# A change to a kernel

A Trainium2 kernel in raw Bass. Each change is traced through the code before it is run; then its result is given, and at the end why.

## The inputs

The reference program's inputs, by name, type and shape:

~~~text
x: float32 [2, 1024, 2048]
ctx_4096: float32 [2, 2048, 2048]
g_xattn: float32 [1]
g_ffn: float32 [1]
L0_xattn_x1_scale: float32 [1]
L0_xattn_x1_zp: float32 [1]
L0_xattn_x2_scale: float32 [1]
L0_xattn_x2_zp: float32 [1]
L0_ffn_U: float32 [2048, 512]
L0_ffn_S: float32 [512]
L0_ffn_V: float32 [2048, 512]
~~~

## The kernel

This version passes the check below. Parts that the changes do not touch are left out, as marked.

~~~python
import concourse.bass as bass
from concourse import mybir
from contextlib import ExitStack
def gated_block_program(nc, x, ctx_in, params, U_t, S, V, out):
    f32, bf16, f16 = mybir.dt.float32, mybir.dt.bfloat16, mybir.dt.float16
    i32, u8 = mybir.dt.int32, mybir.dt.uint8
    ALU, ACT, AX = mybir.AluOpType, mybir.ActivationFunctionType, mybir.AxisListType
    P = 128
    NB, SEQ, D = x.shape
    RANK = V.shape[1]
    KT = D // P
    RT = RANK // P
    W = 512
    HW = 1024
    NQ = D // W
    TB = SEQ // P
    NT = NB * TB
    CK = 2
    CQ = KT // CK
    CB = NQ * CQ
    R = 4
    G = 3
    NST = 10
    CG = 4
    GW = P // CG
    H_PE = (5,)
    X_PE = TB - 1
# ... lines 28 to 31 left out
    OFFSET_PAIR = 2.0 ** 73 * (1.0 + 200.0 / 2.0 ** 16)
# ... lines 33 to 41 left out
    with es:
        def sb(name, shape, dt):
            return es.enter_context(nc.sbuf_tensor(name, shape, dt))
        def sem(name):
            return es.enter_context(nc.semaphore(name))
        q2 = sb("q2", [P, NQ, KT, W], f16)
        v_hl = sb("v_hl", [P, KT, 2, W], f16)
# ... lines 49 to 52 left out
        qT = sb("qT", [P, 2, KT, P], f16)
        xn = sb("xn", [P, HW], f32)
        xs = sb("xs", [P, 2, 2, HW], f16)
        xT = sb("xT", [P, 2, 2, KT // 2, P], f16)
        hbuf = sb("hbuf", [P, 2, 2 * RT, P], f16)
        stage = sb("stage", [P, 2, CK, W], f32)
        u8r = sb("u8r", [P, NU8, CK * W], u8)
        ident = sb("ident", [P, P], f16)
        ones_f = sb("ones_f", [P, P], f32)
        ones = sb("ones", [P, P], f16)
        ones_part = sb("ones_part", [P, P], f16)
# ... lines 64 to 81 left out
        flat2 = lambda a: a.rearrange("p a w -> p (a w)")
        v_room = v_hl[:, :, :, :].rearrange("p k a w -> p k (a w)").bitcast(f32)
        q2_room = q2[:, :, :, :].rearrange("p n k w -> p n (k w)").bitcast(f32)\
            .rearrange("p n (s a w) -> p n s a w", s=4, a=CK)
        stages = [v_room[:, CK * i:CK * i + CK, :] for i in range(8)] + [stage[:, i, :, :] for i in range(2)]
        xT_q = lambda g: xT[:, g, :, :, :].rearrange("p a k w -> p (a k) w")
        q_in = {0: qT[:, 1, :, :], 1: xT_q(0), 2: xT_q(1)}
        qT_of = lambda t: q_in[t] if t < G else qT[:, (t + 1) % 2, :, :]
# ... lines 90 to 92 left out
        u_homes = [(qn[:, :].bitcast(f32), flat2(qT[:, 1, :, :]).bitcast(f32)),
                   (flat2(v_raw[:, 3 * NQ:3 * NQ + 2, :]), flat2(v_raw[:, 3 * NQ + 2:KT, :])),
                   (flat2(stage[:, 0, :, :]), flat2(stage[:, 1, :, :])),
                   (flat2(u8r[:, 0:4, :]).bitcast(f32), flat2(u8r[:, 4:8, :]).bitcast(f32))]
# ... lines 97 to 109 left out
        v_in = [sem(f"v_in{i}") for i in range(CQ)]
        u_in = [sem(f"u_in{n}") for n in range(NQ)]
        qT_in = sem("qT_in")
        xT_in = [sem(f"xT_in{g}") for g in range(2)]
        hT_in = sem("hT_in")
        hT_written = sem("hT_written")
        hT_copied = sem("hT_copied")
# ... lines 117 to 122 stand in the diff
        tanh_ready = sem("tanh_ready")
        small = sem("small")
        ratio_ready = sem("ratio_ready")
        centre_ready = sem("centre_ready")
        const_ready = sem("const_ready")
        smax_ready = sem("smax_ready")
        ctx_u8 = sem("ctx_u8")
        q2_act = sem("q2_act")
        q2_pool = sem("q2_pool")
        colsum_done = sem("colsum_done")
        parts_hi = sem("parts_hi")
        parts_lo = sem("parts_lo")
        colsum_summed = sem("colsum_summed")
# ... lines 136 to 146 left out
        t_read = sem("t_read")
        x1_row = sem("x1_row")
        x1_pre = sem("x1_pre")
        s1_done = sem("s1_done")
        x1_ready = sem("x1_ready")
# ... lines 152 to 167 left out
        split_lo = sem("split_lo")
        xt = lambda t: ring[:, t % R, :]
        xq = lambda t, n: ring[:, t % R, n * W:(n + 1) * W]
        MIXED = [(6, 0), (6, 1), (7, 0), (6, 2), (6, 3), (7, 1), (7, 2), (7, 3)]
        unit = lambda t, n: G * n + t if t < G else 6 * NQ + MIXED.index((t, n)) if t in (6, 7) else NQ * t + n
        part_count = lambda t, h=1: 2 * t + h + 1 if t < G else 2 * G + t - G + 1
        ON_ACT = (6, 7, 8, 10, 12, 14, 16, 18, 20, 22, 24, 26, 28, 30)
# ... lines 175 to 180 stand in the diff
        x_dma = lambda u: u + 1 - (u > X_PE)
        x_bank = lambda g, half: bank[(2 * g + half) % 3]
        h_dma = lambda u: u + 1 - sum(v <= u for v in H_PE)
        y_bank = lambda i: bank[5 + i % 3]
        part_hi = lambda n: corr[:, n * W:n * W + W // 2].bitcast(f16)
        part_lo = lambda n: corr[:, n * W + W // 2:(n + 1) * W].bitcast(f16)
        chunk = lambda c: (c // CB, c % CB // CQ, c % CQ)
        q2_chunk = lambda c: flat2(q2[:, c % CB // CQ, CK * (c % CQ):CK * (c % CQ) + CK, :])
        q2_low = lambda c: q2_chunk(c).bitcast(u8).rearrange("p (w b) -> p w b", b=2)[:, :, 0]
        KORD = [[12, 13, 14, 15, 8, 9, 10, 11], [0, 1, 2, 3, 4, 5, 6, 7]]
        VORD = [k // 2 for g in KORD for k in g[::2]]
        VP = KT // 2
        GROUPS = ((0, 1), (1, NQ + 1))
        xhalf = lambda t, g: ring[:, t % R, (1 - g) * HW:(2 - g) * HW]
        S1_END = lambda t: unit(t, NQ - 1) + 1
# ... lines 196 to 200 left out
        pair = lambda a: a.rearrange("p (a w) -> p a w", a=CK)
# ... lines 202 to 212 left out
        XN_CHUNK = CB + ORDER.index("xn")
        QN_CHUNK, CORR_CHUNK = used["qn"], max(used["corr0"], used["corr1"])
        LANDED = {c: 16 * sum(SPOT[i][1] is SPOT[c][1] for i in range(c + 1)) for c in range(2 * CB)}
        NEXT = {SPOT[c][2]: c for c in range(CB, 2 * CB) if SPOT[c][2] is not None}
        block = es.enter_context(nc.Block())
        @block.gpsimd
        def _(pool):
            def fill(n):
# ... lines 221 to 227 stand in the diff
            def op2(c):
                b, n, i = chunk(c)
                pool.wait_ge(ctx_u8, u8_count(c))
                pool.wait_ge(s1_done, unit(TB * b - 1, n) + 1)
                nc.gpsimd.tensor_scalar(q2_chunk(c), u8r[:, c % NU8, :], OFFSET, 1.0, ALU.add, ALU.mult)\
                    .then_inc(q2_pool, 1)
            def pre_row(t):
                pool.wait_ge(q_u8, part_count(t))
# ... lines 236 to 242 stand in the diff
            nc.gpsimd.memset(ones_f[:, :], 1.0).then_inc(setup_ready, 1)
            nc.gpsimd.memset(ones[:, :], 1.0).then_inc(setup_ready, 1)
            nc.gpsimd.memset(C_EPS, EPS).then_inc(setup_ready, 1)
            pool.wait_ge(setup_ready, 4)
            nc.gpsimd.affine_select(out=ident[:, :], in_=ident[:, :], compare_op=ALU.not_equal, fill=1.0,
                                    base=0, pattern=[[-1, P]], channel_multiplier=1).then_inc(ident_ready, 1)
            nc.gpsimd.memset(ones_part[:, :], 16.0 / GW).then_inc(setup_ready, 1)
            fill(0)
            fill(1)
# ... lines 252 to 264 stand in the diff
                pre(t, NQ - 1)
            for t in range(G, NT):
                if t == TB:
                    for c in range(CB, 2 * CB):
                        op2(c)
                if t not in (6, 7):
                    pre_row(t)
                    for n in range(NQ):
                        pre(t, n)
                elif t == 6:
# ... lines 275 to 279 left out
        def _(sp):
# ... lines 281 to 284 left out
            def load_chunk(c):
# ... lines 286 to 288 left out
                elif c >= NST:
                    sp.wait_ge(q2_pool, pool_count(c - NST))
                sp.dma_start(SPOT[c][0], ctx_k[b, :, CK * i:CK * i + CK, n * W:(n + 1) * W]).then_inc(SPOT[c][1], 16)
            def load_v(j):
                sp.dma_start(v_raw[:, 2 * j:2 * j + 2, :], V_k[:, 2 * j:2 * j + 2, :]).then_inc(v_in[j], 16)
            def q_transpose(t):
                sp.wait_ge(qn_ready, part_count(t))
                if t > G:
                    sp.wait_ge(s1_done, S1_END(t - 2 if t > G + 1 else 0))
                if t in (TB, TB + 1):
                    sp.wait_ge(y_done, NQ * (6 if t == TB else 8))
                sp.dma_start_transpose(qT_of(t), qn[:, :]).then_inc(qT_in, 16)
            def x_transpose_half(u, g):
# ... lines 302 to 305 left out
                else:
                    sp.wait_ge(s1_done, S1_END(G - 1))
                sp.dma_start_transpose(xT[:, g, :, :, :].rearrange("p a k w -> p (a k) w"),
                                       flat2(xs[:, g, :, :])).then_inc(xT_in[g], 16)
            def x_transpose(u):
                x_transpose_half(u, 0)
                x_transpose_half(u, 1)
            def h_transpose(u):
# ... lines 314 to 319 left out
                elif u >= 1:
# ... lines 321 to 332 left out
            def turn(u, h=True, x=None, x_last=None):
                store(u, 0)
                store(u, 1)
                if x is not None:
                    x_transpose(x)
# ... lines 338 to 345 left out
                if x_last is not None:
                    x_transpose(x_last)
# ... lines 348 to 350 left out
            def u_load(n):
# ... lines 352 to 354 left out
                elif n == 1:
                    sp.wait_ge(split_lo, 2)
                elif n == 2:
# ... lines 358 to 371 left out
                load_x(2, n)
            for c in range(3, 9):
                load_chunk(c)
            sp.dma_start(s_all, S.rearrange("(o a) -> o a", o=1).to_broadcast([P, RANK])).then_inc(s_in, 16)
            for c in range(9, 12):
                load_chunk(c)
            for n in range(NQ):
# ... lines 379 to 391 stand in the diff
            x_transpose(2)
            store(0, 0)
            h_transpose(1)
            store(0, 1)
            load_x(4, 0)
            load_x(4, 1)
            store(0, 2)
# ... lines 399 to 401 left out
            x_transpose(3)
            q_transpose(4)
            turn(1)
            q_transpose(5)
            turn(2)
            x_transpose(4)
            for n in range(NQ):
                store(3, n)
            q_transpose(6)
# ... lines 411 to 415 left out
            q_transpose(7)
            x_transpose(6)
# ... lines 418 to 423 left out
            q_transpose(8)
            h_transpose(7)
            turn(6, False)
            q_transpose(9)
            turn(7, False)
            q_transpose(10)
            x_transpose(8)
            x_transpose(9)
            h_transpose(8)
            for u in range(TB, NT - 2):
                if u + 3 < NT:
                    q_transpose(u + 3)
                x_transpose(u + 2)
# ... lines 437 to 444 left out
        def _(pe):
            def q_pieces(t, h):
# ... lines 447 to 450 left out
                for k in range(8):
                    mm = nc.tensor.transpose(dst[:, k * P:(k + 1) * P], qn[:, (8 * h + k) * P:(8 * h + k + 1) * P],
                                             ident[:, :])
                mm.then_inc(t_written, 1)
            def need_chunk(c):
                if c in ON_ACT:
                    pe.wait_ge(q2_act, act_count(c))
                else:
                    pe.wait_ge(q2_pool, pool_count(c))
            def colsum(b, n, k0=0, k1=KT):
                if k0 == 0 and b == 0 and n >= 2:
                    pe.wait_ge(corr_ready, n - 1)
                if k0 == 0 and b > 0:
                    if n < NQ - 1:
                        pe.wait_ge(x1_ready, S1_END(TB - 1))
                    else:
                        pe.wait_ge(h_hi, TB - 1)
                        pe.wait_ge(h_lo, TB - 1)
# ... lines 469 to 489 stand in the diff
                if k0 == 0:
                    if t < G:
                        if n == 0:
                            pe.wait_ge(t_read, 2 * t + 1)
                        if n >= 2:
                            pe.wait_ge(x1_ready, unit(t, n - 2) + 1)
                    else:
                        if n == 0:
                            pe.wait_ge(qT_in, 16 * (t - G + 1))
                        if i < NQ * G + 3:
                            pe.wait_ge(x1_ready, unit(i - NQ * G, 2) + 1)
                        else:
                            pe.wait_ge(x1_ready, i - 2)
                        if t == TB and n == 0:
                            pe.wait_ge(corr_ready, 2 * NQ - 1)
                for k in range(k0, k1):
                    if t < G and n == 0 and k == KT // 2:
                        pe.wait_ge(t_read, 2 * t + 2)
                    mm = nc.tensor.matmul(unit_bank(t, n)[:, :], qT_of(t)[:, k, :], q2[:, n, k, :],
                                          start=(k == 0), stop=(k == KT - 1))
                if k1 == KT:
                    mm.then_inc(s1_done, 1)
            def s1(t):
                for n in range(NQ):
                    s1_part(t, n)
            def mm3(u):
                if u == 0:
                    pe.wait_ge(corr_ready, NQ - 1)
                elif u == 1:
                    pe.wait_ge(x1_ready, unit(0, NQ - 1) + 1)
# ... lines 520 to 523 left out
                if u - 2 in H_PE:
                    pe.wait_ge(hT_copied, H_PE.index(u - 2) + 1)
                if u == TB:
                    pe.wait_ge(corr_ready, 2 * NQ)
                for g in range(2):
# ... lines 529 to 532 left out
                    for a, k in enumerate(KORD[g]):
                        if u == 0 and a % 2 == 0:
                            pe.wait_ge(split_hi, VORD.index(k // 2) + 1)
# ... lines 536 to 538 left out
                    for a, k in enumerate(KORD[g]):
                        if u == 0 and a % 2 == 0:
                            pe.wait_ge(split_lo, VORD.index(k // 2) + 1)
                        mm = nc.tensor.matmul(h_bank(u)[:, :], xT[:, g, 0, k % 8, :], v_hl[:, k, 1, :],
                                              start=False, stop=(g == 1 and a == 7))
                    mm.then_inc(mm3_half, 1)
            def x_pieces(g):
                pe.wait_ge(xs_hi, 2 * X_PE + g + 1)
                pe.wait_ge(xs_lo, 2 * X_PE + g + 1)
                for half in range(2):
                    if 2 * g + half < 3:
                        pe.wait_ge(x1_ready, S1_END(TB - 1) - (2, 1, 0)[2 * g + half])
# ... lines 551 to 553 left out
                    for k in range(8):
                        mm = nc.tensor.transpose(dst[:, k * P:(k + 1) * P], xs[:, g, half, k * P:(k + 1) * P], ident[:, :])
                    mm.then_inc(xT_written, 1)
            def h_pieces(u):
# ... lines 558 to 560 left out
                for k in range(2 * RT):
                    mm = nc.tensor.transpose(dst[:, k * P:(k + 1) * P], hs[:, k, :], ident[:, :])
                mm.then_inc(hT_written, 1)
            def mm4(u):
                if u in H_PE:
                    pe.wait_ge(hT_copied, H_PE.index(u) + 1)
                else:
                    pe.wait_ge(hT_in, 16 * h_dma(u))
                for n in range(NQ):
                    i = NQ * u + n
                    if i < 2:
                        pe.wait_ge(x1_ready, unit(1 + i, NQ - 1) + 1)
                    elif i == 2:
                        pe.wait_ge(corr_ready, NQ)
                        pe.wait_ge(norm_ready, 2)
                    else:
                        pe.wait_ge(y_ready, i - 2)
                    if u == 0:
# ... lines 579 to 585 stand in the diff
                            o = h * W // 2
                            if h == 1:
                                pe.wait_ge(y_ready, i - 1)
                            dst, w = y_bank(i + h)[:, o:o + W // 2], u_hl[:, n, :, :, o:o + W // 2]
                            for r in range(RT):
                                nc.tensor.matmul(dst, t_hi[:, r, :], w[:, r, 0, :], start=(r == 0), stop=False)
                                nc.tensor.matmul(dst, t_lo[:, r, :], w[:, r, 0, :], start=False, stop=False)
                            for r in range(RT):
                                mm = nc.tensor.matmul(dst, t_hi[:, r, :], w[:, r, 1, :], start=False, stop=(r == RT - 1))
                            mm.then_inc(y_done, 1)
# ... lines 596 to 599 left out
                    for r in range(RT):
                        if u == 0:
                            pe.wait_ge(split_lo, VP + RT * n + r + 1)
                        mm = nc.tensor.matmul(y_bank(i)[:, :], t_hi[:, r, :], u_hl[:, n, r, 1, :],
                                              start=False, stop=(r == RT - 1))
                    mm.then_inc(y_done, 1)
            def norm_sums(g):
                c0, c1 = 8 * g, 8 * g + 8
                pe.wait_ge(sq_done, c1)
                if g == 0:
                    pe.wait_ge(corr_ready, NQ - 1)
                    dst = bank[3][:, c0:c1]
                else:
                    pe.wait_ge(corr_ready, NQ)
                    dst = bank[7][:, c0:c1]
# ... lines 615 to 651 stand in the diff
            mm4(0)
            mm3(2)
            mm4(1)
            mm3(3)
            s1(4)
            mm4(2)
            s1(5)
            mm4(3)
            mm3(4)
            for i, (t, n) in enumerate(MIXED):
                if i == 2:
                    mm3(5)
                s1_part(t, n)
# ... lines 665 to 667 left out
            x_pieces(0)
            mm4(5)
            x_pieces(1)
            mm3(7)
            mm4(6)
            for n in range(NQ - 1):
                colsum(1, n)
# ... lines 675 to 681 stand in the diff
            mm3(8)
            s1(10)
            for u in range(TB, NT - 1):
                mm3(u + 1)
                mm4(u)
                if u + 3 < NT:
                    s1(u + 3)
            mm4(NT - 1)
        @block.scalar
        def _(act):
# ... lines 692 to 698 stand in the diff
                if c >= CB + NU8:
                    act.wait_ge(q2_pool, pool_count(c - NU8))
                nc.scalar.activation(u8r[:, c % NU8, :], flat2(SPOT[c][0]), ACT.Identity,
                                     bias=P_Z2, scale=C_R2).then_inc(ctx_u8, 1)
            def refill(c):
                b, n, i = chunk(c)
                if SPOT[c][2] is not None:
                    act.wait_ge(ctx_u8, u8_count(SPOT[c][2]))
                act.dma_start(SPOT[c][0], ctx_k[b, :, CK * i:CK * i + CK, n * W:(n + 1) * W]).then_inc(SPOT[c][1], 16)
# ... lines 708 to 712 left out
            def op2(t):
                if t < G:
# ... lines 715 to 726 left out
            def qT_half(t, h):
                act.wait_ge(t_written, 2 * t + h + 1)
                nc.scalar.activation(qT_of(t)[:, 8 * h:8 * h + 8, :].rearrange("p k w -> p (k w)"),
                                     bank[4 + 2 * (t % 2) + h][:, :].bitcast(f16), ACT.Copy).then_inc(t_read, 1)
# ... lines 731 to 740 left out
            def x_hi_half(u, g):
                scale, bias = ln2[:, u % 2, 8:9], ln2[:, u % 2, 9:10]
# ... lines 743 to 745 left out
                elif u > 0:
                    act.wait_ge(xT_in[g], 16 * x_dma(u - 1))
                nc.scalar.activation(xs[:, g, 0, :], xhalf(u, g), ACT.Identity, bias=bias, scale=scale).then_inc(xs_hi, 1)
            def x_hi(u):
                x_hi_half(u, 0)
                x_hi_half(u, 1)
            def hid_hi(u):
                act.wait_ge(mm3_half, 2 * u + 2)
                if u - 1 in H_PE:
                    act.wait_ge(hT_written, H_PE.index(u - 1) + 1)
                elif u > 0:
                    act.wait_ge(hT_in, 16 * h_dma(u - 1))
                else:
                    act.wait_ge(s1_done, S1_END(G - 1))
                nc.scalar.activation(hs[:, 0:RT, :].rearrange("p k w -> p (k w)"), h_bank(u)[:, :], ACT.Copy, scale=HS)\
                    .then_inc(h_hi, 1)
            def hT_copy(u):
                act.wait_ge(hT_written, H_PE.index(u) + 1)
# ... lines 764 to 784 stand in the diff
            def square(i, src):
                if squares[0]:
                    act.wait_ge(sq_done, squares[0])
                squares[0] += 1
                nc.scalar.activation(junk, src, ACT.Square, accum_out=ssq[:, i:i + 1]).then_inc(sq_done, 1)
            def v_square(j):
                act.wait_ge(v_in[j], 16)
                square(j, v_raw[:, 2 * j:2 * j + 2, :].rearrange("p k w -> p (k w)"))
# ... lines 793 to 796 left out
            def v_high(i):
                act.wait_ge(norm_ready, 1)
                k = slice(2 * VORD[i], 2 * VORD[i] + 2)
# ... lines 800 to 802 left out
                nc.scalar.activation(v_hl[:, k, 0, :], v_raw[:, k, :], ACT.Copy, scale=wsc[:, 3, 0:1])\
                    .then_inc(split_hi, 1)
            def u_high(n):
                act.wait_ge(norm_ready, 2)
                act.wait_ge(split_lo, VP + RT * (0, 0, 0, 2)[n])
                for r in range(RT):
                    nc.scalar.activation(u_hl[:, n, r, 0, :], u_raw(n, r), ACT.Copy, scale=us_scale[:, n, r:r + 1])\
# ... lines 810 to 822 left out
            op2(1)
            qT_half(1, 0)
            root1(2)
            qT_half(1, 1)
            op1(6)
            op1(7)
            op2(2)
# ... lines 830 to 852 stand in the diff
            x_hi(0)
            for i in range(VP):
                v_high(i)
            root2(1)
            u_squares(2)
            x_hi_half(1, 0)
            u_squares(0)
            x_hi_half(1, 1)
            u_squares(3)
            u_squares(1)
            root2(2)
# ... lines 864 to 873 left out
            x_hi(3)
# ... lines 875 to 884 left out
            x_hi(4)
# ... lines 886 to 899 left out
            act.wait_ge(qT_in, 16 * (7 - G + 1))
            refill(CB + ORDER.index("qn"))
            hid_hi(5)
            stream(8, 10)
            act.wait_ge(x1_pre, S1_END(TB - 1))
            refill(CB + ORDER.index("corr0"))
            refill(CB + ORDER.index("corr1"))
            stream(10, 12)
            root2(6)
            x_hi(6)
# ... lines 910 to 913 left out
            act.wait_ge(s1_done, S1_END(TB - 1))
            for i in range(4):
                refill(CB + ORDER.index(f"room{i}"))
            hT_copy(5)
            x_hi_half(7, 1)
            stream(17, 22)
            hid_hi(6)
            stream(22, 26)
            root1(8)
            stream(26, 30)
            op2(8)
            hid_hi(7)
# ... lines 926 to 936 stand in the diff
            root2(8)
            x_hi(8)
            root2(9)
            x_hi(9)
            hid_hi(8)
            for u in range(TB, NT - 1):
                if u + 2 < NT:
                    root2(u + 2)
                    x_hi(u + 2)
# ... lines 946 to 950 left out
        def _(dve):
            ts, stt, tt = nc.vector.tensor_scalar, nc.vector.scalar_tensor_tensor, nc.vector.tensor_tensor
# ... lines 953 to 960 left out
            def ratios():
# ... lines 962 to 966 left out
                step(ts(C_C, C_C, MAGIC, None, ALU.subtract))
                step(ts(C_C2, P_Z2, 0.0, -OFFSET, ALU.mult, ALU.add))
                ts(C_NC, C_C, -1.0, None, ALU.mult).then_inc(centre_ready, 1)
                dve.wait_ge(centre_ready, 1)
            def constants():
                step(tt(C_F, P_Z, C_C, ALU.subtract))
                dve.wait_ge(tanh_ready, 1)
                step(ts(C_A, C_TG1, P_S1, P_S2, ALU.mult, ALU.mult))
                step(ts(C_AF, C_F, C_A, -1.0, ALU.mult, ALU.mult))
                ts(C_AFF, C_AF1, -float(D), C_F2, ALU.mult, ALU.mult).then_inc(const_ready, 1)
                dve.wait_ge(const_ready, 1)
            def largest_s():
# ... lines 979 to 981 left out
                ts(C_SMAX, C_SMIN, -1.0, C_SMAX, ALU.mult, ALU.max).then_inc(smax_ready, 1)
                dve.wait_ge(smax_ready, 1)
# ... lines 984 to 988 left out
            def variance1(t):
# ... lines 990 to 993 left out
                early(ts(neg, mean, -1.0, None, ALU.mult))
                early(ts(half_var, var, EPS, -0.5, ALU.add, ALU.mult))
            def quantise(t):
                neg, root, half_var, y, ratio, a, scale, bias = [ln1[:, t % 2, i:i + 1] for i in range(2, 10)]
                dve.wait_ge(root1_ready, t + 1)
                step(nc.vector.reciprocal(y, root))
                early(ts(ratio, y, C_R1, None, ALU.mult))
                step(ts(a, half_var, y, y, ALU.mult, ALU.mult))
                step(ts(scale, a, 1.5, ratio, ALU.add, ALU.mult))
                step(ts(bias, neg, scale, P_Z1, ALU.mult, ALU.add))
                if 0 < t <= G:
                    dve.wait_ge(t_written, 2 * t)
                elif t > G:
                    dve.wait_ge(qT_in, 16 * (t - G))
                if t == R:
                    dve.wait_ge(split_lo, VP + RT)
                if t == TB:
                    dve.wait_ge(ctx_u8, u8_count(QN_CHUNK))
                if t < G:
                    for h in range(2):
                        ts(x_u8[:, h * HW:(h + 1) * HW], ring[:, t % R, h * HW:(h + 1) * HW], scale, bias,
                           ALU.mult, ALU.add).then_inc(q_u8, 1)
                else:
                    ts(x_u8, xt(t), scale, bias, ALU.mult, ALU.add).then_inc(q_u8, 1)
            def row_correction(t):
                dve.wait_ge(qn_ready, part_count(t))
                if t >= R:
                    dve.wait_ge(x1_row, t - R + 1)
                if t < G:
                    ins = ts(bvec[:, t % R, 1:2], r1p[:, t % R, 0:1], r1p[:, t % R, 1:2], C_AF2, ALU.add, ALU.mult)
                else:
# ... lines 1025 to 1035 stand in the diff
                    x1_unit(t, n)
            def variance2(u):
                mean, var, neg, _, half_var = [ln2[:, u % 2, i:i + 1] for i in range(5)]
                dve.wait_ge(st2_ready, S1_END(u))
                if u >= 2:
                    dve.wait_ge(xs_hi, 2 * (u - 1))
                nc.vector.bn_aggr(ln2[:, u % 2, 0:2], st2[:, u % R, :, :]).then_inc(var2_ready, 1)
                dve.wait_ge(var2_ready, u + 1)
                early(ts(neg, mean, -1.0, None, ALU.mult))
                early(ts(half_var, var, EPS, -0.5, ALU.add, ALU.mult))
            def scale2(u):
                neg, root, half_var, y, scaled, a, scale, bias = [ln2[:, u % 2, i:i + 1] for i in range(2, 10)]
                dve.wait_ge(root2_ready, u + 1)
                step(nc.vector.reciprocal(y, root))
                early(ts(scaled, y, XS, None, ALU.mult))
                step(ts(a, half_var, y, y, ALU.mult, ALU.mult))
                step(ts(scale, a, 1.5, scaled, ALU.add, ALU.mult))
                ts(bias, neg, scale, None, ALU.mult).then_inc(ln2_ready, 1)
# ... lines 1054 to 1056 left out
            def x_lo_half(u, g):
                mean, scale = ln2[:, u % 2, 0:1], ln2[:, u % 2, 8:9]
                if 2 * u + g > 0:
                    dve.wait_ge(xs_lo, 2 * u + g)
                if u == 6 and g == 0:
                    dve.wait_ge(ctx_u8, u8_count(XN_CHUNK))
                ts(xn[:, :], xhalf(u, g), mean, scale, ALU.subtract, ALU.mult).then_inc(xn_ready, 1)
                dve.wait_ge(xn_ready, 2 * u + g + 1)
                dve.wait_ge(xs_hi, 2 * u + g + 1)
                tt(xs[:, g, 1, :], xn[:, :], xs[:, g, 0, :], ALU.subtract).then_inc(xs_lo, 1)
# ... lines 1067 to 1070 left out
                for half in range(2):
                    dve.wait_ge(xT_written, 2 * g + half + 1)
                    dve.wait_ge(mm3_half, 2 * (X_PE - 1) + g + 1)
                    nc.vector.tensor_copy(xT[:, g, half, :, :].rearrange("p k w -> p (k w)"),
                                          x_bank(g, half)[:, :].bitcast(f16)).then_inc(xT_copied, 1)
            def hid_lo(u):
                dve.wait_ge(h_hi, u + 1)
# ... lines 1078 to 1086 stand in the diff
                    for h in range(2):
                        o = h * W // 2
                        dve.wait_ge(y_done, i + 1 + h)
                        stt(xq(u, n)[:, o:o + W // 2], y_bank(i + h)[:, o:o + W // 2], cy[:, n:n + 1],
                            xq(u, n)[:, o:o + W // 2], ALU.mult, ALU.add).then_inc(y_ready, 1)
                    return
                dve.wait_ge(y_done, i + 1)
                stt(xq(u, n), y_bank(i)[:, :], cy[:, n:n + 1], xq(u, n), ALU.mult, ALU.add).then_inc(y_ready, 1)
# ... lines 1095 to 1097 left out
            def norm_sum_up(g):
                w0, w1 = GROUPS[g]
                dve.wait_ge(norm_sum, g + 1)
                if g == 0:
                    sums = bank[3][:, 0:8]
                else:
                    sums = bank[7][:, 8:16].rearrange("p (n a) -> p n a", a=2)
                nc.vector.tensor_reduce(wsc[:, 0, w0:w1], sums, AX.X, ALU.add).then_inc(norm_total, 1)
            def norm(g):
                w0, w1 = GROUPS[g]
                root, power, scale = [wsc[:, i, w0:w1] for i in range(1, 4)]
                dve.wait_ge(norm_root, g + 1)
                step(ts(root, root, C_SMAX if g else 1.0, 1e-30, ALU.mult, ALU.max))
                step(ts(power.bitcast(i32), root.bitcast(i32), 0x7F800000, None, ALU.bitwise_and))
                step(nc.vector.reciprocal(scale, power))
                step(ts(scale, scale, WS, None, ALU.mult))
                if g == 0:
                    step(ts(C_TV, power, 1.0 / (XS * HS * WS * WS), None, ALU.mult))
                    ts(C_TV, C_TV, C_TG2, None, ALU.mult).then_inc(norm_ready, 1)
                else:
                    step(ts(cy[:, :], power, C_TV, None, ALU.mult))
                    for n in range(NQ):
                        ins = ts(us_scale[:, n, :], s_col, wsc[:, 3, 1 + n:2 + n], None, ALU.mult)
                    ins.then_inc(norm_ready, 1)
                dve.wait_ge(norm_ready, g + 1)
            def v_low(i):
                k = slice(2 * VORD[i], 2 * VORD[i] + 2)
                dve.wait_ge(split_hi, i + 1)
                stt(v_hl[:, k, 1, :], v_raw[:, k, :], wsc[:, 3, 0:1], v_hl[:, k, 0, :], ALU.mult, ALU.subtract)\
                    .then_inc(split_lo, 1)
            def u_low(n):
                for r in range(RT):
# ... lines 1130 to 1135 stand in the diff
            quantise(0)
            sums1(1)
            variance1(1)
            quantise(1)
            sums1(2)
            variance1(2)
            quantise(2)
            constants()
            row_correction(0)
            row_correction(1)
# ... lines 1146 to 1166 stand in the diff
            v_low(0)
            variance2(1)
            v_low(1)
            scale2(1)
            for i in range(2, 4):
                v_low(i)
            x_lo_half(1, 0)
            for i in range(4, VP):
                v_low(i)
            x_lo_half(1, 1)
            variance2(2)
            norm_sum_up(1)
            scale2(2)
            norm(1)
# ... lines 1181 to 1204 left out
            x1_unit(4, 0)
            sums1(5)
            variance1(5)
            x1_unit(4, 1)
# ... lines 1209 to 1238 left out
            x1_unit(7, 0)
# ... lines 1240 to 1242 left out
            x1_unit(7, 1)
# ... lines 1244 to 1260 left out
            xT_copy(1)
            quantise(8)
            hid_lo(7)
            row_correction(8)
            y_unit(6, 0)
            y_unit(6, 1)
            sums1(9)
# ... lines 1268 to 1276 stand in the diff
            row_correction(9)
# ... lines 1278 to 1284 stand in the diff
            row_correction(10)
            x1_units(8, (1, 2, 3))
            stats2(8)
            x_lo(8)
            x1_units(9, range(NQ))
            stats2(9)
            x_lo(9)
# ... lines 1292 to 1294 left out
            x1_unit(10, 2)
            for u in range(TB, NT):
                if u + 2 < NT:
                    x1_unit(u + 2, 3)
# ... lines 1299 to 1308 left out
                if u + 3 < NT:
# ... lines 1310 to 1312 left out
                    x1_unit(u + 3, 2)
# ... lines 1314 to 1322 left out
    S = _np.asarray(inputs['L0_ffn_S'])
# ... lines 1324 to 1337 left out
~~~

## The check

Each version is built for the chip and then run in the instruction-level simulator with its race detector on. The run must end, and the outputs must be finite and agree with the reference within bounds. A version can fail by a data race, a semaphore race, a deadlock, NaN or inf, wrong values, a read of memory that it has not written, or a refusal by the build. The simulator fills memory that was never written with NaN and refuses most reads of bytes that still belong to an earlier tile.

## Change 1, to the kernel above

~~~diff
--- before.py
+++ after.py
@@ -117,6 +117,7 @@
         xT_written = sem("xT_written")
         xT_copied = sem("xT_copied")
         q2_filled = sem("q2_filled")
+        q2_filled_dve = sem("q2_filled_dve")
         y_stored = [[sem(f"y_stored{i}_{n}") for n in range(NQ)] for i in range(R)]
         setup_ready = sem("setup_ready")
         ident_ready = sem("ident_ready")
@@ -175,6 +176,7 @@
         act_count = lambda c: sum(i <= c for i in ON_ACT)
         pool_count = lambda c: c + 1 - act_count(c)
         u8_count = lambda c: c - CB + 1
+        POOL_FILLS = (0, 1, 3)
         unit_bank = lambda t, n: bank[4 * (n % 2) + t] if t < G else bank[(unit(t, n) - NQ * G) % 3]
         colsum_bank = lambda b, n: bank[4 * (n % 2) + 3] if b == 0 else bank[n]
         h_bank = lambda u: bank[3 + u % 2]
@@ -221,7 +223,10 @@
                 nc.gpsimd.memset(flat2(q2[:, n, :, :]).bitcast(f32), OFFSET_PAIR).then_inc(q2_filled, 1)
             def op1(c):
                 pool.wait_ge(SPOT[c][1], LANDED[c])
-                pool.wait_ge(q2_filled, c // CQ + 1)
+                if c // CQ in POOL_FILLS:
+                    pool.wait_ge(q2_filled, POOL_FILLS.index(c // CQ) + 1)
+                else:
+                    pool.wait_ge(q2_filled_dve, 1)
                 if c == 0:
                     pool.wait_ge(centre_ready, 1)
                 nc.gpsimd.tensor_scalar(q2_low(c), flat2(SPOT[c][0]), C_R2, P_Z2, ALU.mult, ALU.add).then_inc(q2_pool, 1)
@@ -236,7 +241,10 @@
                 pool.wait_ge(row_ready, t + 1)
                 nc.gpsimd.tensor_scalar(xt(t), xt(t), bvec[:, t % R, 1:2], 1.0, ALU.add, ALU.mult).then_inc(x1_row, 1)
             def pre(t, n):
-                pool.wait_ge(x1_row, t + 1)
+                if t < G:
+                    pool.wait_ge(x1_ready, unit(t, n) + 1)
+                else:
+                    pool.wait_ge(x1_row, t + 1)
                 pool.wait_ge(corr_ready, NQ * (t // TB) + n + 1)
                 nc.gpsimd.tensor_tensor(xq(t, n), xq(t, n), corr[:, n * W:(n + 1) * W], ALU.add).then_inc(x1_pre, 1)
             nc.gpsimd.memset(ident[:, :], 0.0).then_inc(setup_ready, 1)
@@ -252,13 +260,13 @@
             for c in range(CQ):
                 if c not in ON_ACT:
                     op1(c)
-            fill(2)
-            fill(3)
             for n in range(NQ - 1):
                 for i, c in enumerate(range(CQ * (n + 1) + 1, CQ * (n + 2), 2)):
                     op1(c)
                     if n == 0 and i < G:
                         pre_row(i)
+                if n == 0:
+                    fill(3)
                 for t in range(G):
                     pre(t, n)
             for t in range(G):
@@ -379,13 +387,13 @@
                 load_x(3, n)
             for c in range(12, CB):
                 load_chunk(c)
+            q_transpose(G)
             for i in range(CQ):
                 load_v(VORD[i])
-            q_transpose(G)
             u_load(2)
             u_load(3)
+            x_transpose(0)
             u_load(0)
-            x_transpose(0)
             u_load(1)
             x_transpose(1)
             h_transpose(0)
@@ -469,21 +477,18 @@
                 for k in range(k0, k1):
                     if k % CK == 0:
                         need_chunk(CB * b + CQ * n + k // CK)
-                    if b == 0:
-                        mm = nc.tensor.matmul(colsum_bank(b, n)[:, :], ones[:, :], q2[:, n, k, :],
-                                              start=(k == 0), stop=(k == KT - 1))
-                    else:
-                        g = k % CG * GW
-                        mm = nc.tensor.matmul(colsum_bank(b, n)[g:g + GW, :], ones[:, g:g + GW], q2[:, n, k, :],
-                                              start=(k < CG), stop=(k >= KT - CG), tile_position=(0, g))
+                    g = k % CG * GW
+                    mm = nc.tensor.matmul(colsum_bank(b, n)[g:g + GW, :], ones[:, g:g + GW], q2[:, n, k, :],
+                                          start=(k < CG), stop=(k >= KT - CG), tile_position=(0, g))
                 if k1 == KT:
                     mm.then_inc(colsum_done, 1)
-            def colsum_total(n):
+            def colsum_total(b, n):
+                i = NQ * b + n
                 pe.wait_ge(setup_ready, 5)
-                pe.wait_ge(parts_hi, n + 1)
-                pe.wait_ge(parts_lo, n + 1)
-                nc.tensor.matmul(colsum_bank(1, n)[:, :], ones_part[:, :], part_hi(n), start=True, stop=False)
-                nc.tensor.matmul(colsum_bank(1, n)[:, :], ones_part[:, :], part_lo(n), start=False, stop=True)\
+                pe.wait_ge(parts_hi, i + 1)
+                pe.wait_ge(parts_lo, i + 1)
+                nc.tensor.matmul(colsum_bank(b, n)[:, :], ones_part[:, :], part_hi(n), start=True, stop=False)
+                nc.tensor.matmul(colsum_bank(b, n)[:, :], ones_part[:, :], part_lo(n), start=False, stop=True)\
                     .then_inc(colsum_summed, 1)
             def s1_part(t, n, k0=0, k1=KT):
                 i = unit(t, n)
@@ -579,7 +584,7 @@
                         pe.wait_ge(split_hi, VP + RT * (n + 1))
                     if u == TB - 1 and n == 2:
                         for j in range(NQ - 1):
-                            colsum_total(j)
+                            colsum_total(1, j)
                     t_hi, t_lo = hT_of(u)[:, 0:RT, :], hT_of(u)[:, RT:2 * RT, :]
                     if i == NQ * NT - 1:
                         for h in range(2):
@@ -615,37 +620,39 @@
                 nc.tensor.matmul(dst, ones_f[:, :], ssq[:, c0:c1], start=True, stop=True).then_inc(norm_sum, 1)
             pe.wait_ge(setup_ready, 4)
             pe.wait_ge(ident_ready, 1)
-            colsum(0, 0, 0, CK)
             q_pieces(0, 0)
             q_pieces(0, 1)
-            colsum(0, 0, CK, 2 * CK)
-            s1_part(0, 0, 0, 2 * CK)
-            colsum(0, 0, 2 * CK, 3 * CK)
-            s1_part(0, 0, 2 * CK, 3 * CK)
+            s1_part(0, 0, 0, CK)
+            colsum(0, 0, 0, CG)
+            s1_part(0, 0, CK, 3 * CK)
             q_pieces(1, 0)
             q_pieces(1, 1)
             s1_part(1, 0, 0, 3 * CK)
             for i in range(3, 7):
                 if i == 6:
                     q_pieces(2, 0)
-                colsum(0, 0, CK * i, CK * i + CK)
+                if i % 2 == 1:
+                    colsum(0, 0, CK * i - CK, CK * i + CK)
                 for t in range(2):
                     s1_part(t, 0, CK * i, CK * i + CK)
             q_pieces(2, 1)
             s1_part(2, 0, 0, 7 * CK)
-            colsum(0, 0, 7 * CK, KT)
+            colsum(0, 0, 6 * CK, KT)
             for t in range(G):
                 s1_part(t, 0, 7 * CK, KT)
             for n in range(1, NQ):
                 for i in range(CQ):
-                    colsum(0, n, CK * i, CK * i + CK)
+                    if i % 2 == 1:
+                        colsum(0, n, CK * i - CK, CK * i + CK)
                     for t in range(G if n < NQ - 1 else 1):
                         s1_part(t, n, CK * i, CK * i + CK)
+                    if i == 2:
+                        colsum_total(0, n - 1)
             s1_part(1, NQ - 1)
-            s1_part(2, NQ - 1, 0, 8)
+            colsum_total(0, NQ - 1)
+            s1_part(2, NQ - 1)
+            s1(G)
             norm_sums(0)
-            s1_part(2, NQ - 1, 8)
-            s1(G)
             mm3(0)
             norm_sums(1)
             mm3(1)
@@ -675,7 +682,7 @@
             mm4(7)
             colsum(1, NQ - 1)
             s1_part(8, 0)
-            colsum_total(NQ - 1)
+            colsum_total(1, NQ - 1)
             for n in range(1, NQ):
                 s1_part(8, n)
             s1(9)
@@ -692,7 +699,10 @@
             def op1(c):
                 act.wait_ge(SPOT[c][1], LANDED[c])
                 if c < CB:
-                    act.wait_ge(q2_filled, c // CQ + 1)
+                    if c // CQ in POOL_FILLS:
+                        act.wait_ge(q2_filled, POOL_FILLS.index(c // CQ) + 1)
+                    else:
+                        act.wait_ge(q2_filled_dve, 1)
                     nc.scalar.activation(q2_low(c), flat2(SPOT[c][0]), ACT.Identity,
                                          bias=P_Z2, scale=C_R2).then_inc(q2_act, 1)
                     return
@@ -764,21 +774,19 @@
                 act.wait_ge(s1_done, S1_END(6))
                 nc.scalar.activation(hT_of(u)[:, :, :].rearrange("p k w -> p (k w)"), h_bank(u)[:, :].bitcast(f16), ACT.Copy)\
                     .then_inc(hT_copied, 1)
-            def column_parts(n):
-                act.wait_ge(colsum_done, NQ + n + 1)
-                act.wait_ge(x1_pre, unit(TB - 1, n) + 1)
-                if n == 0:
-                    act.wait_ge(ctx_u8, u8_count(CORR_CHUNK))
-                nc.scalar.activation(part_hi(n), colsum_bank(1, n)[:, :], ACT.Copy, scale=1.0 / 16.0).then_inc(parts_hi, 1)
+            def column_parts(b, n):
+                act.wait_ge(colsum_done, NQ * b + n + 1)
+                if b == 0 and n == NQ - 1:
+                    act.wait_ge(smax_ready, 1)
+                elif b == 1:
+                    act.wait_ge(x1_pre, unit(TB - 1, n) + 1)
+                    if n == 0:
+                        act.wait_ge(ctx_u8, u8_count(CORR_CHUNK))
+                nc.scalar.activation(part_hi(n), colsum_bank(b, n)[:, :], ACT.Copy, scale=1.0 / 16.0).then_inc(parts_hi, 1)
             def column_correction(b, n):
-                if b > 0:
-                    act.wait_ge(colsum_summed, n + 1)
-                else:
-                    act.wait_ge(colsum_done, n + 1)
-                    if n == 0:
-                        act.wait_ge(const_ready, 1)
-                    elif n == NQ - 1:
-                        act.wait_ge(smax_ready, 1)
+                act.wait_ge(colsum_summed, NQ * b + n + 1)
+                if b == 0 and n == 0:
+                    act.wait_ge(const_ready, 1)
                 nc.scalar.activation(corr[:, n * W:(n + 1) * W], colsum_bank(b, n)[:, :], ACT.Identity,
                                      bias=C_AFF, scale=C_AF1).then_inc(corr_ready, 1)
             squares = [0]
@@ -830,23 +838,32 @@
             qT_half(2, 0)
             op1(8)
             qT_half(2, 1)
-            for c in (10, 12, 14):
-                op1(c)
+            op1(10)
+            column_parts(0, 0)
+            op1(12)
+            op1(14)
             column_correction(0, 0)
             root1(3)
-            for c in (16, 18):
-                op1(c)
+            op1(16)
+            op1(18)
+            column_parts(0, 1)
             op2(3)
-            for c in (20, 22):
-                op1(c)
+            op1(20)
+            op1(22)
             column_correction(0, 1)
-            for c in (24, 26, 28, 30):
-                op1(c)
+            op1(24)
+            op1(26)
+            column_parts(0, 2)
+            op1(28)
+            op1(30)
             column_correction(0, 2)
-            for j in VORD[0:5]:
-                v_square(j)
+            v_square(VORD[0])
+            v_square(VORD[1])
+            column_parts(0, 3)
+            v_square(VORD[2])
+            v_square(VORD[3])
             column_correction(0, 3)
-            for j in VORD[5:8]:
+            for j in VORD[4:8]:
                 v_square(j)
             root2(0)
             weight_root(0)
@@ -926,11 +943,11 @@
             stream(30, 32)
             root1(9)
             for n in range(NQ - 1):
-                column_parts(n)
+                column_parts(1, n)
             for n in range(NQ - 1):
                 column_correction(1, n)
             op2(9)
-            column_parts(3)
+            column_parts(1, 3)
             column_correction(1, 3)
             root1(10)
             op2(10)
@@ -1025,11 +1042,22 @@
                     ins = ts(bvec[:, t % R, 1:2], r1p[:, t % R, 0:1], C_AF2, None, ALU.mult)
                 ins.then_inc(row_ready, 1)
             def x1_unit(t, n):
+                x1_evict(t, n)
+                x1_stats(t, n)
+            def x1_evict(t, n):
                 i = unit(t, n)
-                dve.wait_ge(x1_pre, i + 1)
+                if t < G:
+                    dve.wait_ge(x1_row, t + 1)
+                else:
+                    dve.wait_ge(x1_pre, i + 1)
                 dve.wait_ge(s1_done, i + 1)
                 stt(xq(t, n), unit_bank(t, n)[:, :], C_A, xq(t, n), ALU.mult, ALU.add).then_inc(x1_ready, 1)
-                dve.wait_ge(x1_ready, i + 1)
+            def x1_stats(t, n):
+                i = unit(t, n)
+                if t < G:
+                    dve.wait_ge(x1_pre, i + 1)
+                else:
+                    dve.wait_ge(x1_ready, i + 1)
                 nc.vector.bn_stats(st2[:, t % R, n, :], xq(t, n)).then_inc(st2_ready, 1)
             def x1_units(t, ns):
                 for n in ns:
@@ -1078,9 +1106,9 @@
                 flat = lambda a: a.rearrange("p k w -> p (k w)")
                 stt(flat(hs[:, RT:2 * RT, :]), h_bank(u)[:, :], HS, flat(hs[:, 0:RT, :]), ALU.mult, ALU.subtract)\
                     .then_inc(h_lo, 1)
-            def column_low(n):
-                dve.wait_ge(parts_hi, n + 1)
-                stt(part_lo(n), colsum_bank(1, n)[:, :], 1.0 / 16.0, part_hi(n), ALU.mult, ALU.subtract).then_inc(parts_lo, 1)
+            def column_low(b, n):
+                dve.wait_ge(parts_hi, NQ * b + n + 1)
+                stt(part_lo(n), colsum_bank(b, n)[:, :], 1.0 / 16.0, part_hi(n), ALU.mult, ALU.subtract).then_inc(parts_lo, 1)
             def y_unit(u, n):
                 i = NQ * u + n
                 if i == NQ * NT - 1:
@@ -1130,6 +1158,7 @@
                     dve.wait_ge(split_hi, VP + RT * n + r + 1)
                     stt(u_hl[:, n, r, 1, :], u_raw(n, r), us_scale[:, n, r:r + 1], u_hl[:, n, r, 0, :],
                         ALU.mult, ALU.subtract).then_inc(split_lo, 1)
+            nc.vector.memset(flat2(q2[:, 2, :, :]).bitcast(f32), OFFSET_PAIR).then_inc(q2_filled_dve, 1)
             ratios()
             sums1(0)
             variance1(0)
@@ -1146,21 +1175,31 @@
             row_correction(2)
             largest_s()
             for n in range(NQ - 1):
+                for t in range(G):
+                    x1_evict(t, n)
+                column_low(0, n)
                 if n == 0:
                     sums1(3)
                     variance1(3)
                     quantise(3)
-                for t in range(G):
-                    x1_unit(t, n)
+                else:
+                    for t in range(G):
+                        x1_stats(t, n - 1)
                 if n == 1:
                     row_correction(3)
-            x1_unit(0, NQ - 1)
+            x1_evict(0, NQ - 1)
+            column_low(0, NQ - 1)
+            for t in range(G):
+                x1_stats(t, NQ - 2)
+            x1_evict(1, NQ - 1)
+            x1_stats(0, NQ - 1)
             variance2(0)
             norm_sum_up(0)
             scale2(0)
             norm(0)
-            x1_unit(1, NQ - 1)
-            x1_unit(2, NQ - 1)
+            x1_evict(2, NQ - 1)
+            x1_stats(1, NQ - 1)
+            x1_stats(2, NQ - 1)
             x_lo_half(0, 0)
             x_lo_half(0, 1)
             x1_unit(3, 0)
@@ -1268,9 +1307,8 @@
             variance1(9)
             y_unit(6, 2)
             y_unit(6, 3)
-            column_low(0)
-            column_low(1)
-            column_low(2)
+            for n in range(NQ - 1):
+                column_low(1, n)
             quantise(9)
             y_unit(7, 0)
             y_unit(7, 1)
@@ -1278,7 +1316,7 @@
             sums1(10)
             y_unit(7, 2)
             y_unit(7, 3)
-            column_low(3)
+            column_low(1, 3)
             variance1(10)
             quantise(10)
             x1_unit(8, 0)
~~~

### Trace

1. The hunks in diff order.
- 117: adds semaphore `q2_filled_dve`.
- 175: adds `POOL_FILLS = (0, 1, 3)`.
- Pool `op1`: the wait for the fill of q2 group c // CQ is split between two semaphores.
- Pool `pre`: for t < G it waits on `x1_ready` instead of `x1_row`.
- Pool main: `fill(2)` goes, `fill(3)` moves after the second op1 group.
- SP: `q_transpose(G)` and `x_transpose(0)` move earlier.
- PE `colsum`: the column-tiled form is used for both batches. `colsum_total(b, n)` now has b.
- PE `mm4`: call renamed.
- PE main: colsum runs in pieces of four k, after some s1 pieces. Totals for batch 0 are added, and `norm_sums(0)` moves after `s1(G)`.
- PE tail: call renamed.
- ACT `op1`, `column_parts(b, n)`, `column_correction`: batch 0 now goes through `part_hi` in corr.
- ACT main and tail: parts are interleaved with op1 and v_square.
- DVE `x1_unit`: split into `x1_evict` and `x1_stats`. `column_low(b, n)` gains b.
- DVE main: memset of q2[:, 2], reordered evict/stats, batch 0 column_low. In the tail, calls are renamed.

2. Fills. Pool increments `q2_filled` for groups 0, 1, 3, so their waits are 1, 2, 3. `POOL_FILLS.index(c // CQ) + 1` gives c=0: 1, c=9: 2, c=25: 3. Group 2 waits `q2_filled_dve` 1, raised by the DVE memset placed before `ratios()`. OFFSET_PAIR is 2^73(1 + 200/2^16): exponent byte 200, mantissa 0x6400, so bits 0x64006400, exact in fp32. The VectorE operand is an fp32 SBUF view, which is legal. Closed by these counts.

3. Column-tiled colsum for b=0. g = k % 4 * 32 gives output partitions 0, 32, 64, 96, one quadrant each. `start=(k < CG)` opens each quadrant once. The Trainium skill, on PSUM, states that a starting matmul clears bits only in the bank and the quadrants it writes, so k=1 does not disturb quadrant 0. Pieces for n=0 are 0–4, 4–8 (i=3), 8–12 (i=5), 12–16, and for n≥1 they fall at i=1, 3, 5, 7. Each k occurs once and k1 == KT once. Closed.

4. Who tells PE that a q2 chunk is ready? The only waits are in `colsum`: `if k % CK == 0: need_chunk(...)`. The printed body of `s1_part` waits on `t_read`, `x1_ready`, `qT_in` or `corr_ready`, then issues `nc.tensor.matmul(unit_bank(t, n)[:, :], qT_of(t)[:, k, :], q2[:, n, k, :], ...)`. It has no `need_chunk`. The old main sequence always ran colsum over a chunk before s1 over it, and that order supplied the wait.

5. The new opening is `s1_part(0, 0, 0, CK)`, then `colsum(0, 0, 0, CG)`, then `s1_part(0, 0, CK, 3 * CK)`. The colsum covers k=0..3, so it waits for chunks 0 and 1, that is `q2_pool` ≥ 1 and ≥ 2. The last call reads k=2..5, chunks 1 and 2. Chunk 2 is not in ON_ACT, so Pool's `op1(2)` writes `q2_low(2)` and raises `q2_pool` to 3. Does anything else bring PE behind that write? Between the colsum and the k=4 matmul, k0 is CK, so the k0 waits are skipped. The k=8 wait for `t_read` is not reached either. Pool increment 2 says only that `op1(1)` finished. Nothing waits for 3 until `colsum(0, 0, 4, 8)` at i=3, after `s1_part(1, 0, 0, 3 * CK)` has also read chunk 2. The read of q2[:, 0, 4:6, :] and the Pool write of its low bytes are unordered.

6. Could the first call be covered by `t_read` ≥ 1? That comes from ACT `qT_half(0, 0)`, after PE's transposes of qn. The printed waits in that chain do not name `q2_pool`, but parts of ACT `op2` and of `q_pieces` are left out, so the finding stands on chunk 2, where no omitted line lies between.

7. Middle trip, n=1. At i=0 no colsum runs and `s1_part(t, 1, 0, 2)` reads chunk 8. ACT's `op1(8)` precedes `qT_half(2, 1)`, and PE has waited `t_read` 6, so engine order may cover that one. At i=1 colsum waits for chunks 8 and 9. At i=2 `s1_part(0, 1, 4, 6)` reads chunk 10. ACT runs `op1(10)` after `qT_half(2, 1)`, and its `q2_act` count is first awaited in the colsum at i=3. Unordered again. At n=3, i=6 reads chunk 30 before its wait at i=7. The pattern repeats at every even i from there.

8. Batch 0 parts. column_parts(0, 0) waits `colsum_done` 1 and reads bank 3. column_low(0, 0) waits `parts_hi` 1. colsum_total(0, 0) waits both parts before it rewrites bank 3, and the correction waits `colsum_summed` 1. colsum(0, 2) reuses bank 3 after `corr_ready` 1. Group 3 adds `smax_ready` before writing corr. For the correction's write over the parts, `colsum_summed` is raised by the second total matmul, and matmuls complete in program order by the tensor engine page of the Trainium skill. Closed.

9. x1 for t < G. Evict waits `x1_row` t+1 and `s1_done`; pre waits `x1_ready` unit+1; stats waits `x1_pre` unit+1. x1_stats(t, 0) needs corr_ready 1, hence total(0, 0), hence column_low(0, 0), which DVE issues before it. No cycle here.

10. The moved `norm_sums(0)`. PE now runs `s1(G)` first. unit(3, n) = 12 + n. Units 12, 13, 14 wait `x1_ready` 7, 8, 9. Unit 15 is not below NQ * G + 3 = 15, so it waits `x1_ready` ≥ 13. On DVE, before `norm_sum_up(0)`, the evictions are nine for n=0..2 plus (0, 3) and (1, 3), eleven in all. `norm_sum_up(0)` waits `norm_sum` 1, raised only by PE's `norm_sums(0)` after unit 15. Evictions 12 and 13 (`x1_evict(2, NQ - 1)`, `x1_unit(3, 0)`) stand behind that DVE wait. PE waits for DVE and DVE for PE: a cycle on every schedule that gets that far.

11. SP. `q_transpose(3)` waits qn_ready part_count(3) = 7 before the V loads. Row 3's quantise on DVE waits for evictions (t, 0) and column_low(0, 0), and these need the batch 0 chunks, all loaded earlier on SP, some in lines left out. V squares on ACT come after correction(0, 2), so they do not feed qn. No cycle appears in the printed lines.

12. Weighing. Two faults are certain: unordered reads of freshly written q2 bytes from the first unit of stage 1 onward (chunk 2, then 10 and others), and a PE/DVE cycle at unit 15 against `norm_sum_up(0)`. The unordered reads are executed in the opening sequence, long before the cycle closes, and the race detector judges ordering by semaphores whatever the timing. The forecast is that a data race on q2 is reported first. If the detector let it by, the run would hang.

Verdict before the run: it fails with a data race (chance of passing: 2 in 100).

### Result

The version failed with a data race.

~~~text
RaceCondition: Single-core race (core 0)
READ(q2) without proper synchronization with prior op WRITE(q2) which is Pool instruction #12, but this READ is only synchronized with Pool instructions through #10.
Prior Instruction I-61 :  PL Memset out=[dt.float32@q2_set:[[16384, 128], [1, 4096]]] mode=Const constant=1677747200  update:S[q2_filled]++1
Current Instruction I-1033 :  PE Matmult wait:S[t_read]>=1 out=[dt.float32@bank0_set:[[512, 128], [1, 512]]] in=[dt.float16@q2_set:[[32768, 128], [1, 512]], dt.float16@qT_set+2048:[[4096, 128], [1, 128]]] start_tensor_calc=True stop_tensor_calc=False tile_size=(128, 128) tile_position=(0, 0) 
~~~

## Trying a fix

Step 4 finds it: `s1_part` lacks `need_chunk`. Step 6's open first call is I-1033 (`bank0`, `t_read` 1), synchronized through Pool #10, while `fill(0)`, I-61, is #12. Waiting inside `s1_part` covers every unit. Step 10's separate `norm_sums(0)` cycle is mended too.

~~~diff
--- before.py
+++ after.py
@@ -509,4 +509,6 @@
                             pe.wait_ge(corr_ready, 2 * NQ - 1)
                 for k in range(k0, k1):
+                    if t < G and k % CK == 0:
+                        need_chunk(CQ * n + k // CK)
                     if t < G and n == 0 and k == KT // 2:
                         pe.wait_ge(t_read, 2 * t + 2)
@@ -652,6 +654,6 @@
             colsum_total(0, NQ - 1)
             s1_part(2, NQ - 1)
+            norm_sums(0)
             s1(G)
-            norm_sums(0)
             mm3(0)
             norm_sums(1)
~~~

Every batch 0 chunk is now awaited before stage 1 reads it, and that wait also covers its fill. Chunks 10, 18 and 26 precede the matching `column_parts` on ACT, so the new waits close no printed cycle. `norm_sums(0)` needs eight squares and three corrections, all obtainable after `colsum_total(0, NQ - 1)`; `x1_ready` 13 can then follow. Left-out aliases of corr or the moved loads remain the main risk. Chance of passing: 82 in 100.

The patched version passed the check.

The run confirms that the patched version passes; it was not run on a chip. The patch cures the race. "Waiting inside `s1_part` covers every unit" is false: the wait stands under `if t < G`, and later rows rely on earlier waits. Rows 1 and 2 repeat row 0's wait. The swap gives up the move of `norm_sums(0)` behind `s1(G)`; by the printed waits, any place between there and unit 15 would also break the cycle. No run tested either hunk alone.

## Why change 1 failed

PE may read a piece of `q2` only after a wait that orders the read behind the fill and the write of that chunk. In the printed code `need_chunk` serves for that. Before the change, `colsum(0, 0, 0, CK)` ran ahead of every stage 1 matmul on the same queue and carried that wait for chunk 0, and later pieces of `colsum` did so for the later chunks. The change put `s1_part(0, 0, 0, CK)` ahead of the first `colsum`.

A chip is exposed too. The Trainium skill's architecture page calls unsynchronised access by independent engines a real hazard, and PE could multiply unfilled or half-written `q2`. No chip run shows it.

The trace in hindsight. Step 4 decided it, and step 5 followed it to chunk 2. The message names an earlier pair, the first matmul against the fill. Step 6 had left the first call open because of unprinted lines, and the result settles that `t_read` ≥ 1 does not cover it. Steps 7 and 11 also lean on unprinted lines.

Step 10's count holds. Its cycle was not reported in the failing version, since the race came first. The patched version lacks it, and its run ended.

To carry over. When a change reorders two consumers on one engine and only one of them waits for the data, check for each buffer piece that a wait covering its writes still comes before the new first reader, in that reader or earlier on the same queue. Include the very first trip and the initial fill.
